# Last-block schedule: layer-1 matmuls spread over the second gram pass, with the matching ReLUs moved to the tail of the scalar stream

A Trainium2 kernel in raw Bass, reviewed for correctness before it was run.

## The reference

~~~python
import numpy as np
import jax
import jax.numpy as jnp
def _softmax(x, axis=-1):
    return jax.nn.softmax(x, axis=axis)
def _gelu(x):
    return jax.nn.gelu(x, approximate=True)
def _silu(x):
    return jax.nn.silu(x)
def _sigmoid(x):
    return jax.nn.sigmoid(x)
def _layernorm(x, axis=-1, eps=1e-05):
    m = jnp.mean(x, axis=axis, keepdims=True)
    v = jnp.var(x, axis=axis, keepdims=True)
    return (x - m) / jnp.sqrt(v + eps)
def _scatter_add(tgt, idx, src, axis=0):
    return tgt.at[idx].add(src)
def _segment_sum(src, seg, n):
    return jax.ops.segment_sum(src, seg, n)
kernel_name = 'mk_dlrm_tower_d1_rec_r8_55c258'
def setup_inputs(seed: int=0):
    np.random.seed(seed)
    _w = jnp.asarray
    def _rec_inputs():
        import jax
        import jax.numpy as jnp
        _tk = jax.random.key(seed)
        ids = jnp.stack([jax.random.randint(jax.random.fold_in(_tk, 200 + f), (2048,), 0, v, jnp.int32) for f, v in enumerate([12500, 1250, 1000, 12500, 1250, 1250, 1000, 125000, 1000, 1000, 12500, 1000, 1250, 1000, 12500, 1000, 1250, 1000, 12500, 1000, 1000, 12500, 12500, 12500, 1250, 1250])], axis=1)
        tbl_0 = 0.05 * jax.random.normal(jax.random.fold_in(_tk, 500 + 0), (12500, 128), jnp.float32)
        tbl_1 = 0.05 * jax.random.normal(jax.random.fold_in(_tk, 500 + 1), (1250, 128), jnp.float32)
        tbl_2 = 0.05 * jax.random.normal(jax.random.fold_in(_tk, 500 + 2), (1000, 128), jnp.float32)
        tbl_3 = 0.05 * jax.random.normal(jax.random.fold_in(_tk, 500 + 3), (12500, 128), jnp.float32)
        tbl_4 = 0.05 * jax.random.normal(jax.random.fold_in(_tk, 500 + 4), (1250, 128), jnp.float32)
        tbl_5 = 0.05 * jax.random.normal(jax.random.fold_in(_tk, 500 + 5), (1250, 128), jnp.float32)
        tbl_6 = 0.05 * jax.random.normal(jax.random.fold_in(_tk, 500 + 6), (1000, 128), jnp.float32)
        tbl_7 = 0.05 * jax.random.normal(jax.random.fold_in(_tk, 500 + 7), (125000, 128), jnp.float32)
        tbl_8 = 0.05 * jax.random.normal(jax.random.fold_in(_tk, 500 + 8), (1000, 128), jnp.float32)
        tbl_9 = 0.05 * jax.random.normal(jax.random.fold_in(_tk, 500 + 9), (1000, 128), jnp.float32)
        tbl_10 = 0.05 * jax.random.normal(jax.random.fold_in(_tk, 500 + 10), (12500, 128), jnp.float32)
        tbl_11 = 0.05 * jax.random.normal(jax.random.fold_in(_tk, 500 + 11), (1000, 128), jnp.float32)
        tbl_12 = 0.05 * jax.random.normal(jax.random.fold_in(_tk, 500 + 12), (1250, 128), jnp.float32)
        tbl_13 = 0.05 * jax.random.normal(jax.random.fold_in(_tk, 500 + 13), (1000, 128), jnp.float32)
        tbl_14 = 0.05 * jax.random.normal(jax.random.fold_in(_tk, 500 + 14), (12500, 128), jnp.float32)
        tbl_15 = 0.05 * jax.random.normal(jax.random.fold_in(_tk, 500 + 15), (1000, 128), jnp.float32)
        tbl_16 = 0.05 * jax.random.normal(jax.random.fold_in(_tk, 500 + 16), (1250, 128), jnp.float32)
        tbl_17 = 0.05 * jax.random.normal(jax.random.fold_in(_tk, 500 + 17), (1000, 128), jnp.float32)
        tbl_18 = 0.05 * jax.random.normal(jax.random.fold_in(_tk, 500 + 18), (12500, 128), jnp.float32)
        tbl_19 = 0.05 * jax.random.normal(jax.random.fold_in(_tk, 500 + 19), (1000, 128), jnp.float32)
        tbl_20 = 0.05 * jax.random.normal(jax.random.fold_in(_tk, 500 + 20), (1000, 128), jnp.float32)
        tbl_21 = 0.05 * jax.random.normal(jax.random.fold_in(_tk, 500 + 21), (12500, 128), jnp.float32)
        tbl_22 = 0.05 * jax.random.normal(jax.random.fold_in(_tk, 500 + 22), (12500, 128), jnp.float32)
        tbl_23 = 0.05 * jax.random.normal(jax.random.fold_in(_tk, 500 + 23), (12500, 128), jnp.float32)
        tbl_24 = 0.05 * jax.random.normal(jax.random.fold_in(_tk, 500 + 24), (1250, 128), jnp.float32)
        tbl_25 = 0.05 * jax.random.normal(jax.random.fold_in(_tk, 500 + 25), (1250, 128), jnp.float32)
        _rk = jax.random.fold_in(_tk, 7)
        r_dense_features = -0.000520686 + 1.00062 * jax.random.normal(jax.random.fold_in(_rk, 101), (2048, 128), jnp.float32)
        W_top1 = 0.0405887 * jax.random.normal(jax.random.fold_in(_tk, 801), (607, 512), jnp.float32)
        W_top2 = 0.0441942 * jax.random.normal(jax.random.fold_in(_tk, 802), (512, 256), jnp.float32)
        W_top3 = 0.0625 * jax.random.normal(jax.random.fold_in(_tk, 803), (256, 1), jnp.float32)
        b_top1 = jnp.zeros((512,), jnp.float32)
        b_top2 = jnp.zeros((256,), jnp.float32)
        return (r_dense_features, ids, tbl_0, tbl_1, tbl_2, tbl_3, tbl_4, tbl_5, tbl_6, tbl_7, tbl_8, tbl_9, tbl_10, tbl_11, tbl_12, tbl_13, tbl_14, tbl_15, tbl_16, tbl_17, tbl_18, tbl_19, tbl_20, tbl_21, tbl_22, tbl_23, tbl_24, tbl_25, W_top1, b_top1, W_top2, b_top2, W_top3)
    r_dense_features, ids, tbl_0, tbl_1, tbl_2, tbl_3, tbl_4, tbl_5, tbl_6, tbl_7, tbl_8, tbl_9, tbl_10, tbl_11, tbl_12, tbl_13, tbl_14, tbl_15, tbl_16, tbl_17, tbl_18, tbl_19, tbl_20, tbl_21, tbl_22, tbl_23, tbl_24, tbl_25, W_top1, b_top1, W_top2, b_top2, W_top3 = _rec_inputs()
    def _L0_rec_setup():
        import jax, jax.numpy as jnp
        import numpy as np
        NUM_SPARSE = 26
        EMBED_DIM = 128
        BATCH = 2048
        key = jax.random.key(seed)
        k1, k2 = jax.random.split(key)
        dense_features = jax.random.normal(k1, (BATCH, EMBED_DIM), dtype=jnp.float32)
        sparse_features = jax.random.normal(k2, (BATCH, NUM_SPARSE, EMBED_DIM), dtype=jnp.float32)
        return {'dense_features': dense_features, 'sparse_features': sparse_features}
    _L0_rec_all = _L0_rec_setup()
    _L0_rec_in = {k: v for k, v in _L0_rec_all.items() if k in ()}
    del _L0_rec_all
    return {'r_dense_features': r_dense_features, 'ids': ids, 'tbl_0': tbl_0, 'tbl_1': tbl_1, 'tbl_2': tbl_2, 'tbl_3': tbl_3, 'tbl_4': tbl_4, 'tbl_5': tbl_5, 'tbl_6': tbl_6, 'tbl_7': tbl_7, 'tbl_8': tbl_8, 'tbl_9': tbl_9, 'tbl_10': tbl_10, 'tbl_11': tbl_11, 'tbl_12': tbl_12, 'tbl_13': tbl_13, 'tbl_14': tbl_14, 'tbl_15': tbl_15, 'tbl_16': tbl_16, 'tbl_17': tbl_17, 'tbl_18': tbl_18, 'tbl_19': tbl_19, 'tbl_20': tbl_20, 'tbl_21': tbl_21, 'tbl_22': tbl_22, 'tbl_23': tbl_23, 'tbl_24': tbl_24, 'tbl_25': tbl_25, 'W_top1': W_top1, 'b_top1': b_top1, 'W_top2': W_top2, 'b_top2': b_top2, 'W_top3': W_top3}
def reference(r_dense_features, ids, tbl_0, tbl_1, tbl_2, tbl_3, tbl_4, tbl_5, tbl_6, tbl_7, tbl_8, tbl_9, tbl_10, tbl_11, tbl_12, tbl_13, tbl_14, tbl_15, tbl_16, tbl_17, tbl_18, tbl_19, tbl_20, tbl_21, tbl_22, tbl_23, tbl_24, tbl_25, W_top1, b_top1, W_top2, b_top2, W_top3):
    import jax
    import jax.numpy as jnp
    def _L0_rec_ref(dense_features, sparse_features):
        import jax, jax.numpy as jnp
        import numpy as np
        NUM_SPARSE = 26
        EMBED_DIM = 128
        BATCH = 2048
        F = NUM_SPARSE + 1
        combined = jnp.concatenate([dense_features[:, None, :], sparse_features], axis=1)
        interactions = jnp.einsum('bfd,bgd->bfg', combined, combined)
        iu, ju = jnp.triu_indices(F, k=1)
        interactions_flat = interactions[:, iu, ju]
        return jnp.concatenate([dense_features, interactions_flat], axis=1)
    e = jnp.stack([tbl_0[ids[:, 0]], tbl_1[ids[:, 1]], tbl_2[ids[:, 2]], tbl_3[ids[:, 3]], tbl_4[ids[:, 4]], tbl_5[ids[:, 5]], tbl_6[ids[:, 6]], tbl_7[ids[:, 7]], tbl_8[ids[:, 8]], tbl_9[ids[:, 9]], tbl_10[ids[:, 10]], tbl_11[ids[:, 11]], tbl_12[ids[:, 12]], tbl_13[ids[:, 13]], tbl_14[ids[:, 14]], tbl_15[ids[:, 15]], tbl_16[ids[:, 16]], tbl_17[ids[:, 17]], tbl_18[ids[:, 18]], tbl_19[ids[:, 19]], tbl_20[ids[:, 20]], tbl_21[ids[:, 21]], tbl_22[ids[:, 22]], tbl_23[ids[:, 23]], tbl_24[ids[:, 24]], tbl_25[ids[:, 25]]], axis=1)
    z = _L0_rec_ref(r_dense_features, e)
    z = z.reshape(z.shape[0], -1)
    h = jnp.concatenate([z, r_dense_features], axis=1)
    h = jnp.maximum(h @ W_top1 + b_top1, 0.0)
    h = jnp.maximum(h @ W_top2 + b_top2, 0.0)
    y = h @ W_top3
    return y
_drawn_inputs = setup_inputs
def setup_inputs(seed=0):
    import zlib
    import numpy as np
    out = dict(_drawn_inputs(seed))
    spreads = {'b_top1': (0.0, 0.1), 'b_top2': (0.0, 0.1)}
    factors = {}
    for name, (base, spread) in spreads.items():
        noise = np.random.default_rng([zlib.crc32(name.encode()), seed]).standard_normal(out[name].shape)
        drawn = base * np.exp(spread * noise) if base else spread * noise
        out[name] = jnp.asarray(drawn.astype(out[name].dtype))
    for name, factor in factors.items():
        out[name] = (out[name] * factor).astype(out[name].dtype)
    return out
~~~

## The kernel before

This version passed the check below.

~~~python
import concourse.bass as bass
from concourse import mybir
from contextlib import ExitStack
F32 = mybir.dt.float32
F32R = mybir.dt.float32r
I32 = mybir.dt.int32
ALU = mybir.AluOpType
ACT = mybir.ActivationFunctionType
P = 128
TABLES = 26
FEATS = TABLES + 1
SELECTED = [2, 6, 8, 9, 11, 13]
GATHERED = [t for t in range(TABLES) if t not in SELECTED]
TILES = 16
BLOCKS = TILES // 2
N = 2 * P
SLOTS = 28
WIDE = 32
ROWS = 1 + len(GATHERED)
QUAD = 4
QUADS = -(-ROWS // QUAD)
SEL = len(SELECTED)
SEL_ROWS = 1000
CHUNK = 125
CHUNKS = SEL_ROWS // CHUNK
PAIRS = SEL // 2
ONE_HOTS = SEL * CHUNKS
RING = 16
GROUP = 4
BATCH = 4
BATCHES = P // (GROUP * BATCH)
COLS = SLOTS // GROUP
HALF = P // GROUP
H1, H2 = 512, 256
K1, K2 = H1 // P, H2 // P
KZ = COLS + 1
def dlrm(nc, x, ids, sel_ids, gathered_tables, selected_tables, w_dense, w_pairs, b1, w2, b2, w3, y):
    x_v = x.rearrange("(p t) d -> p t d", t=TILES)
    ids_v = ids.rearrange("(p t) f -> p t f", t=TILES)
    ctx = ExitStack()
    with ctx:
        def sb(name, shape, dt=F32):
            return ctx.enter_context(nc.sbuf_tensor(name, shape, dt))
        def pb(name, shape):
            return ctx.enter_context(nc.psum_tensor(name, shape, F32))
        def sem(name):
            return ctx.enter_context(nc.semaphore(name))
        idx = [sb(f"idx{i}", [P, TABLES], I32) for i in range(2)]
        rows = [sb(f"rows{i}", [P, ROWS, P]) for i in range(2)]
        et = sb("et", [P, 2, N, WIDE], F32R)
        table_hi = sb("table_hi", [CHUNK, SEL, CHUNKS, P], F32R)
        table_lo = sb("table_lo", [CHUNK, SEL, CHUNKS, P], F32R)
        sel_idx = sb("sel_idx", [CHUNK, SEL, N])
        first_row = sb("first_row", [CHUNK, 1])
        first_row_int = sb("first_row_int", [CHUNK, 1], I32)
        one_hot = sb("one_hot", [CHUNK, RING, N], F32R)
        w1 = sb("w1", [P, KZ + 1, H1])
        w2_sb = sb("w2_sb", [P, K1, H2])
        w3_sb = sb("w3_sb", [P, K2])
        b1_sb = sb("b1_sb", [P, K1])
        b2_sb = sb("b2_sb", [P, K2])
        y_sb = sb("y_sb", [P, TILES])
        ident = sb("ident", [P, P])
        work = sb("work", [P, SEL * CHUNKS * P])
        ends = [0]
        for size in (SLOTS * 2 * HALF, GROUP * KZ * 2 * HALF, K1 * N, K2 * N):
            ends.append(ends[-1] + size)
        assert QUADS == 6 and PAIRS % 2 == 1 and ends[-1] <= SEL * CHUNKS * P
        gram = work[:, ends[0]:ends[1]].rearrange("p (g s) -> p g s", g=SLOTS)
        pairs = work[:, ends[1]:ends[2]].rearrange("p (i c s) -> p i c s", i=GROUP, c=KZ)
        h1 = work[:, ends[2]:ends[3]].rearrange("p (k n) -> p k n", k=K1)
        h2 = work[:, ends[3]:ends[4]].rearrange("p (k t b) -> p k t b", k=K2, t=2)
        ps_t = [pb(f"ps_t{i}", [P, QUAD, P]) for i in range(2)]
        ps_g = [pb(f"ps_g{i}", [P, BATCH, N]) for i in range(2)]
        ps_m = pb("ps_m", [P, K1, N])
        ps_2 = ps_m[:, 0:K2, :]
        ps_y = ps_m[:, K2, 0:2]
        weights_in = sem("weights_in")
        w1_ready = sem("w1_ready")
        ident_ready = sem("ident_ready")
        zeros_ready = sem("zeros_ready")
        first_row_ready = sem("first_row_ready")
        tables_in = [sem(f"tables_in{i}") for i in range(SEL)]
        tables_hi_ready = sem("tables_hi_ready")
        tables_ready = sem("tables_ready")
        idx_in = [sem(f"idx_in{i}") for i in range(2)]
        x_in = [sem(f"x_in{i}") for i in range(2)]
        gathered = [[sem(f"gathered{i}_{q}") for q in range(QUADS)] for i in range(2)]
        sel_idx_in = sem("sel_idx_in")
        sel_idx_ready = sem("sel_idx_ready")
        one_hot_ready = sem("one_hot_ready")
        one_hot_used = sem("one_hot_used")
        sel_hi = sem("sel_hi")
        sel_lo = sem("sel_lo")
        transposed = sem("transposed")
        et_hi = sem("et_hi")
        et_lo = sem("et_lo")
        gram_ready = sem("gram_ready")
        gram_half = sem("gram_half")
        gram_out = sem("gram_out")
        dense_ready = sem("dense_ready")
        pairs_in = [sem(f"pairs_in{i}") for i in range(GROUP)]
        MOVES = 16 * (GROUP - 1)
        kept = sem("kept")
        last_strip_in = sem("last_strip_in")
        layer1 = sem("layer1")
        h1_ready = sem("h1_ready")
        layer2 = sem("layer2")
        h2_ready = sem("h2_ready")
        layer3 = sem("layer3")
        y_ready = sem("y_ready")
        y_out = sem("y_out")
        def quad_bank(q):
            if q in (0, QUADS - 1):
                return ps_t[q == 0][:, :, :]
            i, half = divmod(q - 1, 2)
            return ps_g[i][:, :, :].rearrange("p s c -> p (s c)")[:, 512 * half:512 * (half + 1)].rearrange(
                "p (q b) -> p q b", q=QUAD)
        def quad(q):
            return range(QUAD * q, min(QUAD * q + QUAD, ROWS))
        def quad_slots(part, par, q):
            return et[:, part, P * par:P * (par + 1), QUAD * q:QUAD * q + len(quad(q))].rearrange("p b f -> p f b")
        def sel_slots(part, k):
            return et[:, part, :, ROWS + 2 * k:ROWS + 2 * k + 2].rearrange("p b f -> p f b")
        def sel_bank(k):
            return ps_t[k % 2][:, :, :].rearrange("p q b -> p (q b)").rearrange("p (f b) -> p f b", f=2)
        def raw_table(i):
            return work[0:CHUNK, CHUNKS * P * i:CHUNKS * P * (i + 1)].rearrange("p (c d) -> p c d", c=CHUNKS)
        def gram_strip(par, m, i):
            s0 = HALF * par + BATCH * m
            return gram[32 * i:32 * i + 32, :, s0:s0 + BATCH].rearrange("p g s -> p s g")
        def diagonal(part, m, i):
            c = SLOTS * (GROUP * part + i)
            return ps_g[m % 2][32 * i:32 * i + 32, :, c:c + SLOTS]
        def strip_columns(i, j):
            return gram[32 * i:32 * i + 32, COLS * j:COLS * (j + 1), :]
        def move_strip(engine, n, i, arrived):
            engine.wait_ge(gram_out, 2 * BATCHES * (n + 1))
            for j in range(GROUP):
                if j != i:
                    engine.dma_start(pairs[32 * j:32 * j + 32, i, 0:COLS, :], strip_columns(i, j)).then_inc(arrived, 16)
        block = ctx.enter_context(nc.Block())
        @block.sync
        def _(sp):
            def load_tile(par, tile):
                sp.dma_start(idx[par][:, :], ids_v[:, bass.ds(tile, 1), :].rearrange("p t f -> p (t f)")).then_inc(idx_in[par], 16)
                sp.dma_start(rows[par][:, 0, :], x_v[:, bass.ds(tile, 1), :].rearrange("p t d -> p (t d)")).then_inc(x_in[par], 16)
            def load_sel_idx(n):
                src = sel_ids[bass.ds(n, 1), :, :].rearrange("n f b -> n (f b)").broadcast_to([CHUNK, SEL * N])
                sp.dma_start(sel_idx[:, :, :].bitcast(I32), src.rearrange("p (f b) -> p f b", f=SEL)).then_inc(sel_idx_in, 16)
            load_sel_idx(0)
            load_tile(0, 0)
            for i in range(SEL):
                sp.dma_start(raw_table(i), selected_tables[i].rearrange("(p c) d -> p c d", p=CHUNK)).then_inc(tables_in[i], 16)
            load_tile(1, 1)
            sp.dma_start(w1[:, 0:COLS, :], w_pairs).then_inc(weights_in, 16)
            sp.dma_start(w1[:, COLS:KZ + 1, :], w_dense).then_inc(weights_in, 16)
            sp.dma_start(w2_sb[:, :, :], w2.rearrange("(k p) n -> p k n", p=P)).then_inc(weights_in, 16)
            sp.dma_start(b1_sb[:, :], b1).then_inc(weights_in, 16)
            sp.dma_start(b2_sb[:, :], b2).then_inc(weights_in, 16)
            sp.dma_start(w3_sb[:, :], w3).then_inc(weights_in, 16)
            with sp.Fori(0, BLOCKS - 1) as n:
                sp.wait_ge(one_hot_ready, ONE_HOTS * (n + 1))
                load_sel_idx(n + 1)
                for par in range(2):
                    sp.wait_ge(transposed, QUADS * (2 * n + par + 1))
                    load_tile(par, 2 * n + 2 + par)
                for i in range(GROUP):
                    move_strip(sp, n, i, pairs_in[i])
            for i in range(GROUP - 1):
                move_strip(sp, BLOCKS - 1, i, pairs_in[i])
            sp.wait_ge(y_ready, BLOCKS + 1)
            sp.dma_start(y.rearrange("(p t) o -> p (t o)", t=TILES), y_sb[:, :]).then_inc(y_out, 16)
            sp.wait_ge(y_out, 16)
        @block.gpsimd
        def _(pool):
            pool.memset(ident[:, :], 0.0).then_inc(ident_ready, 1)
            pool.wait_ge(ident_ready, 1)
            pool.affine_select(out=ident[:, :], in_=ident[:, :], compare_op=ALU.not_equal, fill=1.0,
                               base=0, pattern=[[-1, P]], channel_multiplier=1).then_inc(ident_ready, 1)
            pool.iota(first_row_int[:, :], pattern=[[1, 1]], base=0, channel_multiplier=-CHUNKS).then_inc(first_row_ready, 1)
            def gather_tile(par, uses, freed):
                pool.wait_ge(idx_in[par], 16 * uses)
                pool.nop(nofuse=True)
                for q in range(QUADS):
                    if freed is not None:
                        pool.wait_ge(transposed, freed + q + 1)
                        pool.nop(nofuse=True)
                    for f in quad(q):
                        if f:
                            table = GATHERED[f - 1]
                            pool.indirect_dma_start(
                                rows[par][:, f, :], None, gathered_tables[f - 1],
                                bass.IndirectOffsetOnAxis(idx[par][:, table:table + 1], 0)).then_inc(gathered[par][q], 16)
            for par in range(2):
                gather_tile(par, 1, None)
            with pool.Fori(0, BLOCKS - 1) as m:
                for par in range(2):
                    gather_tile(par, m + 2, QUADS * (2 * m + par))
            move_strip(pool, BLOCKS - 1, GROUP - 1, last_strip_in)
        @block.tensor
        def _(pe):
            def select(n, start, end, first=False):
                for c in range(start, end):
                    k, f = c // (2 * CHUNKS), c // CHUNKS
                    if first and c % CHUNKS == 0:
                        pe.wait_ge(tables_ready, f + 1)
                    if k >= 2 and c % (2 * CHUNKS) == 0:
                        pe.wait_ge(sel_lo, PAIRS * n + k - 1)
                    pe.wait_ge(one_hot_ready, ONE_HOTS * n + c + 1)
                    out = sel_bank(k)[:, f % 2, :]
                    nc.tensor.matmul(out, table_hi[:, f, c % CHUNKS, :], one_hot[:, c % RING, :],
                                     start=(c % CHUNKS == 0), stop=False)
                    nc.tensor.matmul(out, table_lo[:, f, c % CHUNKS, :], one_hot[:, c % RING, :],
                                     start=False, stop=(c % CHUNKS == CHUNKS - 1)).then_inc(one_hot_used, 1)
            def transpose_quad(n, par, q, later):
                if q == 0:
                    pe.wait_ge(x_in[par], 16 * (n + 1))
                pe.wait_ge(gathered[par][q], 16 * (len(quad(q)) - (q == 0)) * (n + 1))
                if par == 0 and q in (0, QUADS - 1):
                    pe.wait_ge(sel_lo, PAIRS * n + (PAIRS - 1 if q == 0 else PAIRS))
                if (par or later) and q in (1, 3):
                    pe.wait_ge(gram_out, BATCHES * (2 * n + par) - 1 + q // 2)
                for f in quad(q):
                    last = nc.tensor.transpose(quad_bank(q)[:, f % QUAD, :], rows[par][:, f, :], ident[:, :])
                last.then_inc(transposed, 1)
            def gram_batch(n, par, m):
                if m == 0:
                    pe.wait_ge(et_lo, QUADS * (2 * n + par + 1))
                if m >= 2:
                    pe.wait_ge(gram_out, BATCHES * (2 * n + par) + m - 1)
                for s in range(BATCH):
                    b = P * par + GROUP * (BATCH * m + s)
                    last = nc.tensor.matmul(
                        ps_g[m % 2][:, s, 0:2 * GROUP * SLOTS].rearrange("p (a b f) -> p a b f", a=2, b=GROUP),
                        et[:, 0, b:b + GROUP, :].rearrange("p b f -> p (b f)"),
                        et[:, :, b:b + GROUP, 0:SLOTS], start=True, stop=True)
                last.then_inc(gram_ready, 1)
            def layer_1(n, start, end, last=False):
                for i in range(start, end):
                    h, k = divmod(i, KZ)
                    if i == 0:
                        for strip in range(GROUP - last):
                            pe.wait_ge(pairs_in[strip], MOVES * (n + 1))
                        if last:
                            pe.wait_ge(last_strip_in, MOVES)
                        pe.wait_ge(kept, GROUP * (n + 1))
                        pe.wait_ge(dense_ready, n + 1)
                    if i == K1 // 2 * KZ:
                        pe.wait_ge(y_ready, n + 1)
                    product = nc.tensor.matmul(ps_m[:, h, :], w1[:, k, P * h:P * h + P], pairs[:, :, k, :],
                                            start=(k == 0), stop=(k == KZ - 1))
                    if k == KZ - 1 and h % 2:
                        product.then_inc(layer1, 1)
            def layer_2(n, start, end):
                for i in range(start, end):
                    h, k = divmod(i, K1)
                    if i == 0:
                        pe.wait_ge(h1_ready, K1 * (n + 1))
                    last = nc.tensor.matmul(ps_2[:, h, :], w2_sb[:, k, P * h:P * h + P], h1[:, k, :],
                                            start=(k == 0), stop=(k == K1 - 1))
                if end == K1 * K2:
                    last.then_inc(layer2, 1)
            def layer_3(n):
                pe.wait_ge(h2_ready, K2 * (n + 1))
                for t in range(2):
                    for k in range(K2):
                        last = nc.tensor.matmul(ps_y[:, t:t + 1], h2[:, k, t, :], w3_sb[:, k:k + 1],
                                                start=(k == 0), stop=(k == K2 - 1))
                last.then_inc(layer3, 1)
            def block_step(n, mlp, more):
                select(n, 2 * CHUNKS, ONE_HOTS, not mlp)
                plan = [0, 0, 0, 2, 4, 4] + [1] * BATCHES + [3, 3, 3, 1, 1, 3]
                ends = [sum(plan[:i + 1]) for i in range(len(plan))]
                for i, end in enumerate(ends):
                    if i < QUADS:
                        transpose_quad(n, 0, i, mlp)
                    elif i < QUADS + BATCHES:
                        gram_batch(n, 0, i - QUADS)
                    else:
                        transpose_quad(n, 1, i - QUADS - BATCHES, mlp)
                    if mlp:
                        layer_1(n - 1, end - plan[i], end)
                ahead = (0, 4, 8, 2 * CHUNKS)
                for m in range(BATCHES):
                    gram_batch(n, 1, m)
                    if mlp and 1 <= m <= 4:
                        layer_2(n - 1, 2 * m - 2, 2 * m)
                    if more and m >= 5:
                        first, end = ahead[m - 5:m - 3]
                        select(n + 1, first, end)
                if mlp:
                    layer_3(n - 1)
            pe.wait_ge(ident_ready, 2)
            pe.wait_ge(zeros_ready, 1)
            select(0, 0, 2 * CHUNKS, True)
            block_step(0, False, True)
            pe.wait_ge(w1_ready, 1)
            pe.wait_ge(weights_in, 6 * 16)
            with pe.Fori(1, BLOCKS - 1) as n:
                block_step(n, True, True)
            block_step(BLOCKS - 1, True, False)
            layer_1(BLOCKS - 1, 0, K1 * KZ, True)
            layer_2(BLOCKS - 1, 0, K1 * K2)
            layer_3(BLOCKS - 1)
        @block.scalar
        def _(act):
            def shift_sel_idx(n, f):
                act.wait_ge(sel_idx_in, 16 * (n + 1))
                nc.scalar.activation(sel_idx[:, f, :], sel_idx[:, f, :].bitcast(I32), ACT.Identity,
                                     bias=first_row[:, 0:1]).then_inc(sel_idx_ready, 1)
            def round_selected(n, k):
                act.wait_ge(one_hot_used, ONE_HOTS * n + 2 * CHUNKS * (k + 1))
                nc.scalar.copy(sel_slots(0, k), sel_bank(k)).then_inc(sel_hi, 1)
            def round_tile(n, par, more=False):
                for q in range(QUADS):
                    act.wait_ge(transposed, QUADS * (2 * n + par) + q + 1)
                    nc.scalar.copy(quad_slots(0, par, q), quad_bank(q)[:, 0:len(quad(q)), :]).then_inc(et_hi, 1)
                    if more and q < SEL - 2:
                        shift_sel_idx(n + 1, 2 + q)
            def halve_gram(n, par, m):
                act.wait_ge(gram_ready, BATCHES * (2 * n + par) + m + 1)
                for i in range(GROUP):
                    nc.scalar.mul(gram_strip(par, m, i), diagonal(0, m, i), 0.5).then_inc(gram_half, 1)
            def keep_strips(n):
                act.wait_ge(gram_out, 2 * BATCHES * (n + 1))
                for i in range(GROUP):
                    nc.scalar.copy(pairs[32 * i:32 * i + 32, i, 0:COLS, :], strip_columns(i, i)).then_inc(kept, 1)
            def relu_1(n, bank):
                act.wait_ge(layer1, K1 // 2 * n + bank + 1)
                for h in (2 * bank, 2 * bank + 1):
                    nc.scalar.activation(h1[:, h, :], ps_m[:, h, :], ACT.Relu, bias=b1_sb[:, h:h + 1]).then_inc(h1_ready, 1)
            def relu_2(n):
                act.wait_ge(layer2, n + 1)
                for h in range(K2):
                    nc.scalar.activation(h2[:, h, :, :].rearrange("p t (s i) -> p i t s", i=GROUP),
                                         ps_2[:, h, :].rearrange("p (i t s) -> p i t s", i=GROUP, t=2),
                                         ACT.Relu, bias=b2_sb[:, h:h + 1]).then_inc(h2_ready, 1)
            def block_step(n, mlp, more):
                round_selected(n, 0)
                if mlp:
                    keep_strips(n - 1)
                round_selected(n, 1)
                round_selected(n, 2)
                if mlp:
                    act.wait_ge(dense_ready, n)
                round_tile(n, 0)
                if mlp:
                    for i in range(GROUP):
                        act.wait_ge(pairs_in[i], MOVES * n)
                for m in range(BATCHES):
                    halve_gram(n, 0, m)
                    if more and m in (4, 7):
                        shift_sel_idx(n + 1, (m - 4) // 3)
                    if mlp and m == 6:
                        relu_1(n - 1, 0)
                round_tile(n, 1, more)
                if mlp:
                    relu_1(n - 1, 1)
                for m in range(BATCHES):
                    halve_gram(n, 1, m)
                    if mlp and m == 6:
                        relu_2(n - 1)
            act.wait_ge(first_row_ready, 2)
            for i in range(SEL):
                shift_sel_idx(0, i)
                act.wait_ge(tables_in[i], 16)
                nc.scalar.copy(table_hi[:, i, :, :], raw_table(i)).then_inc(tables_hi_ready, 1)
            block_step(0, False, True)
            act.wait_ge(weights_in, 6 * 16)
            with act.Fori(1, BLOCKS - 1) as n:
                block_step(n, True, True)
            block_step(BLOCKS - 1, True, False)
            keep_strips(BLOCKS - 1)
            relu_1(BLOCKS - 1, 0)
            relu_1(BLOCKS - 1, 1)
            relu_2(BLOCKS - 1)
        @block.vector
        def _(dve):
            def rest_of_selected(n, k):
                dve.wait_ge(sel_hi, PAIRS * n + k + 1)
                nc.vector.tensor_tensor(sel_slots(1, k), sel_bank(k), sel_slots(0, k).bitcast(F32),
                                        ALU.subtract).then_inc(sel_lo, 1)
            LATER = 12
            def make_one_hots(n, start, end, first=False):
                for c in range(start, end):
                    if c % CHUNKS == 0:
                        dve.wait_ge(sel_idx_ready, SEL * n + c // CHUNKS + 1)
                    if not first:
                        dve.wait_ge(one_hot_used, ONE_HOTS * n + c - RING + 1)
                    nc.vector.tensor_scalar(one_hot[:, c % RING, :], sel_idx[:, c // CHUNKS, :],
                                            float(c % CHUNKS), None, ALU.is_equal).then_inc(one_hot_ready, 1)
                    k = (c - LATER + 1) // (2 * CHUNKS) - 1
                    if k >= 0 and (c - LATER + 1) % (2 * CHUNKS) == 0:
                        rest_of_selected(n, k)
            def rest_of_quad(n, par, q):
                dve.wait_ge(et_hi, QUADS * (2 * n + par) + q + 1)
                nc.vector.tensor_tensor(quad_slots(1, par, q), quad_bank(q)[:, 0:len(quad(q)), :],
                                        quad_slots(0, par, q).bitcast(F32), ALU.subtract).then_inc(et_lo, 1)
            def empty_gram(n, par, m):
                for i in range(GROUP):
                    dve.wait_ge(gram_half, GROUP * (BATCHES * (2 * n + par) + m) + i + 1)
                    last = nc.vector.tensor_tensor(gram_strip(par, m, i), diagonal(1, m, i), gram_strip(par, m, i), ALU.add)
                last.then_inc(gram_out, 1)
            def add_dense(n):
                def slot_0(part):
                    return et[:, part, :, 0].rearrange("p (t s i) -> p i t s", t=2, i=GROUP).bitcast(F32)
                nc.vector.tensor_tensor(pairs[:, :, COLS, :].rearrange("p i (t s) -> p i t s", t=2),
                                        slot_0(0), slot_0(1), ALU.add).then_inc(dense_ready, 1)
            def keep_y(n):
                dve.wait_ge(layer3, n + 1)
                nc.vector.tensor_copy(y_sb[:, bass.ds(2 * n, 2)], ps_y).then_inc(y_ready, 1)
            def block_step(n, mlp, more):
                make_one_hots(n, 2 * RING, ONE_HOTS)
                rest_of_selected(n, PAIRS - 1)
                for q in range(QUADS):
                    rest_of_quad(n, 0, q)
                for m in range(BATCHES):
                    empty_gram(n, 0, m)
                for q in range(QUADS):
                    rest_of_quad(n, 1, q)
                    if more and q < 3:
                        make_one_hots(n + 1, RING * q // 3, RING * (q + 1) // 3)
                for m in range(BATCHES):
                    empty_gram(n, 1, m)
                if more:
                    make_one_hots(n + 1, RING, 2 * RING)
                add_dense(n)
                if mlp:
                    keep_y(n - 1)
            nc.vector.memset(et[:, :, :, FEATS:WIDE].rearrange("p a b f -> p (a b) f").bitcast(F32), 0.0).then_inc(zeros_ready, 1)
            nc.vector.memset(y_sb[:, :], 0.0).then_inc(y_ready, 1)
            dve.wait_ge(first_row_ready, 1)
            nc.vector.tensor_copy(first_row[:, :], first_row_int[:, :]).then_inc(first_row_ready, 1)
            for i in range(SEL):
                dve.wait_ge(tables_hi_ready, i + 1)
                nc.vector.tensor_tensor(table_lo[:, i, :, :], raw_table(i), table_hi[:, i, :, :].bitcast(F32),
                                        ALU.subtract).then_inc(tables_ready, 1)
                if i < 2:
                    make_one_hots(0, CHUNKS * i, CHUNKS * (i + 1), True)
            make_one_hots(0, RING, 2 * RING)
            block_step(0, False, True)
            dve.wait_ge(weights_in, 6 * 16)
            nc.vector.tensor_tensor(w1[:, COLS, :], w1[:, COLS, :], w1[:, KZ, :], ALU.add).then_inc(w1_ready, 1)
            with dve.Fori(1, BLOCKS - 1) as n:
                block_step(n, True, True)
            block_step(BLOCKS - 1, True, False)
            keep_y(BLOCKS - 1)
def kernel(**inputs):
    import numpy as np
    import concourse.bacc as bacc
    from concourse.bass_utils import run_bass_kernel_spmd
    nc = bacc.Bacc("TRN2", target_bir_lowering=False, num_devices=1)
    w_top1 = np.asarray(inputs["W_top1"])
    a, b = np.triu_indices(FEATS, k=1)
    slot = np.array([0] + [1 + (GATHERED + SELECTED).index(t) for t in range(TABLES)])
    w_pairs = np.zeros((P, COLS, H1), w_top1.dtype)
    for f, g in ((slot[a], slot[b]), (slot[b], slot[a])):
        w_pairs[32 * (g // COLS) + f, g % COLS] = w_top1[P:P + len(a)]
    ids = np.asarray(inputs["ids"]).reshape(P, BLOCKS, 2, TABLES)
    arrays = {
        "x": inputs["r_dense_features"], "ids": inputs["ids"], "w_pairs": w_pairs,
        "sel_ids": ids[:, :, :, SELECTED].transpose(1, 3, 2, 0).reshape(BLOCKS, SEL, N),
        "w_dense": np.stack([w_top1[0:P], w_top1[P + len(a):]], axis=1),
        "b1": np.asarray(inputs["b_top1"]).reshape(K1, P).T, "w2": inputs["W_top2"],
        "b2": np.asarray(inputs["b_top2"]).reshape(K2, P).T,
        "w3": np.asarray(inputs["W_top3"]).reshape(K2, P).T,
    }
    arrays.update({f"tbl_{i}": inputs[f"tbl_{i}"] for i in range(TABLES)})
    arrays = {k: np.ascontiguousarray(v) for k, v in arrays.items()}
    ap = {k: nc.dram_tensor(k, v.shape, mybir.dt.from_np(v.dtype), kind="ExternalInput").ap() for k, v in arrays.items()}
    y = nc.dram_tensor("y", (TILES * P, 1), F32, kind="ExternalOutput").ap()
    dlrm(nc, ap["x"], ap["ids"], ap["sel_ids"], [ap[f"tbl_{i}"] for i in GATHERED],
         [ap[f"tbl_{i}"] for i in SELECTED], ap["w_dense"], ap["w_pairs"],
         ap["b1"], ap["w2"], ap["b2"], ap["w3"], y)
    return run_bass_kernel_spmd(nc, [arrays], core_ids=[0]).results[0]["y"]
~~~

## The change

In the last block there is no next block whose selection matmuls can fill the tensor engine between the gram batches of the second tile. The change holds back part of layer 1 of the previous block. It issues one such matmul after each gram batch, then finishes layers 1, 2 and 3 of that block once the gram batches are done. On the scalar engine, `relu_1(…, 1)` and `relu_2` of that block move behind `keep_strips`, so the gram drain and the strip moves of the last block start sooner.

~~~diff
--- before.py
+++ after.py
@@ -269,9 +269,9 @@
                                                 start=(k == 0), stop=(k == K2 - 1))
                 last.then_inc(layer3, 1)
             def block_step(n, mlp, more):
                 select(n, 2 * CHUNKS, ONE_HOTS, not mlp)
-                plan = [0, 0, 0, 2, 4, 4] + [1] * BATCHES + [3, 3, 3, 1, 1, 3]
+                plan = [0, 0, 0, 2, 4, 4] + [1] * BATCHES + ([3, 3, 3, 1, 1, 3] if more else [0] * QUADS)
                 ends = [sum(plan[:i + 1]) for i in range(len(plan))]
                 for i, end in enumerate(ends):
                     if i < QUADS:
                         transpose_quad(n, 0, i, mlp)
@@ -281,15 +281,21 @@
                         transpose_quad(n, 1, i - QUADS - BATCHES, mlp)
                     if mlp:
                         layer_1(n - 1, end - plan[i], end)
                 ahead = (0, 4, 8, 2 * CHUNKS)
+                done = ends[-1]
                 for m in range(BATCHES):
                     gram_batch(n, 1, m)
-                    if mlp and 1 <= m <= 4:
+                    if not more:
+                        layer_1(n - 1, done + m, done + m + 1)
+                    elif mlp and 1 <= m <= 4:
                         layer_2(n - 1, 2 * m - 2, 2 * m)
                     if more and m >= 5:
                         first, end = ahead[m - 5:m - 3]
                         select(n + 1, first, end)
+                if not more:
+                    layer_1(n - 1, done + BATCHES, K1 * KZ)
+                    layer_2(n - 1, 0, K1 * K2)
                 if mlp:
                     layer_3(n - 1)
             pe.wait_ge(ident_ready, 2)
             pe.wait_ge(zeros_ready, 1)
@@ -354,13 +360,13 @@
                         shift_sel_idx(n + 1, (m - 4) // 3)
                     if mlp and m == 6:
                         relu_1(n - 1, 0)
                 round_tile(n, 1, more)
-                if mlp:
+                if mlp and more:
                     relu_1(n - 1, 1)
                 for m in range(BATCHES):
                     halve_gram(n, 1, m)
-                    if mlp and m == 6:
+                    if mlp and more and m == 6:
                         relu_2(n - 1)
             act.wait_ge(first_row_ready, 2)
             for i in range(SEL):
                 shift_sel_idx(0, i)
@@ -371,8 +377,10 @@
             with act.Fori(1, BLOCKS - 1) as n:
                 block_step(n, True, True)
             block_step(BLOCKS - 1, True, False)
             keep_strips(BLOCKS - 1)
+            relu_1(BLOCKS - 2, 1)
+            relu_2(BLOCKS - 2)
             relu_1(BLOCKS - 1, 0)
             relu_1(BLOCKS - 1, 1)
             relu_2(BLOCKS - 1)
         @block.vector
~~~

## The check

The check is the build for the chip, then a run in the instruction-level simulator with its race detector on. The run must end, and the outputs must be finite and agree with the reference within bounds. The ways it can end:

A. it passes
B. a data race: two accesses to the same memory (SBUF, PSUM or DRAM) that nothing orders, a PSUM bank conflict among them
C. a semaphore race: a wait that different increments can meet, or an increment or clear that is not ordered with a wait and can change what the wait sees
D. deadlock or hang: instructions wait on each other for ever, whether the build finds the cycle, the simulator stops, or the run times out
E. NaN or inf turns up in an output or on the way
F. wrong values: finite, but they differ from the reference by more than the check allows
G. a read of memory that was never written or still holds another tile's data, or an access out of bounds
H. the build refuses the kernel: no space, an operand or instruction that the hardware rules do not allow, or a check of the builder such as low-precision accumulation
I. the chip stops the program with an error

## The review, before the run

Only the call with `more=False` changes, that is block 7. Block 0 has `more=True`, so the `not more` arms never run with `mlp=False`.

**Counts.** The plan for block 7 is 10 + 8 + 0, so `done = 18`. The loop `layer_1(n - 1, done + m, done + m + 1)` covers i = 18..25, and `layer_1(n - 1, done + BATCHES, K1 * KZ)` covers 26..31. All 32 matmuls are issued once and in order. `layer1` is still incremented at i = 15 and i = 31, giving 13 and 14 for block 6. Those match the waits of `relu_1(6, 0)` and `relu_1(6, 1)`.

**Deadlock.** `keep_strips(7)` waits for `gram_out` 128, which needs gram batches, halvings and adds. After it, `relu_1(6, 1)` needs i = 31, which has no wait of its own. `layer_2(6)` then gets `h1_ready` 28, `relu_2(6)` gets `layer2` 7, and `layer_3(6)` gets `h2_ready` 14. `keep_y(6)` follows and lets `layer_1(7)` pass i = 16. No cycle.

**PSUM `ps_m`.** i = 16 still waits for `y_ready` 7 before bank 1 is written. `layer_2(6)` writes bank 0 after all four ReLU reads. `layer_3(6)` writes bank 1 after `h2_ready`. `layer_1(7)` follows `layer_3(6)` on the same engine. Safe.

**`h1`, `h2`.** `relu_1(7, 0)` waits for `layer1` 15, issued after `layer_2(6)`. `relu_2(7)` waits for `layer2` 8, issued after `layer_3(6)`. Safe.

**`gram`.** Block 7 halvings still follow the `pairs_in` waits and `keep_strips(6)`. Unchanged.

**`pairs`, the place that deserves the least trust.** It is one buffer, without a second copy. Its readers are `pairs[:, :, k, :]` in `layer_1`. Its writers are `keep_strips` on ScalarE, `move_strip` DMAs from SP and Pool, and `add_dense` on VectorE.

No semaphore says that `layer_1(n - 1)` has finished reading before block n writes. The old order was implicit. All 32 matmuls preceded `gram_batch(n, 1, 0)` on the tensor engine, so any wait for the second tile's `gram_out` also covered them. `keep_strips` and `move_strip` wait for `gram_out` at `2 * BATCHES * (n + 1)`, and `add_dense` follows the last `empty_gram`.

In block 7 that order is lost for part of the reads:
- The final gram increment comes from `gram_batch(7, 1, 7)`. Matmuls i = 25..31 (h = 3, k = 1..7) are issued after it.
- `gram_ready` 128 lets ScalarE halve, VectorE add, and `gram_out` reach 128 without any of those seven.
- `keep_strips(7)` then writes `pairs[32 * i:32 * i + 32, i, 0:COLS, :]`, and the DMAs write the other strips, while k = 1..6 are still to be read.
- `add_dense(7)` writes `pairs[:, :, COLS, :]`, which i = 31 reads as k = 7.
- The one wait tied to i = 31 is in `relu_1(6, 1)`, which the change places after `keep_strips(7)`. SP, Pool and VectorE have no such wait before their writes.

The overlap is also likely in time. Seven fp32 matmuls of 256 columns plausibly outlast four 112-element halvings and adds. `add_dense(7)` could then replace block 6's dense column before i = 31 reads it. Without a detector, hidden columns 384..511 of block 6 would mix two blocks' data. A detector reports the unordered write and read first.

Shapes, dtypes, tile sizes and initialisation are untouched. Nothing new is read unwritten, and the build sees the same instructions in another order.

Chances: A 4%, B 89%, C 1%, D 1%, E 0%, F 4%, G 0%, H 1%, I 0%.

Forecast: B

## The result

The version failed with a data race.

~~~text
RaceCondition: Single-core race (core 0)
WRITE(work) without proper synchronization with prior op READ(work) which is PE instruction #1912, but this WRITE is only synchronized with PE instructions through #1905.
Prior Instruction I-1601 :  PE Matmult out=[dt.float32@ps_m_set+768:[[1024, 128], [1, 256]]] in=[dt.float32@work_set+2240:[[6144, 128], [512, 4], [1, 64]], dt.float32@w1_set+3968:[[4608, 128], [1, 128]]] start_tensor_calc=False stop_tensor_calc=True tile_size=(128, 128) tile_position=(0, 0)  update:S[layer1]++1
Current Instruction I-3353 : DVE TensorTensor out=[dt.float32@work_set+2240:[[6144, 128], [512, 4], [1, 64]]] in=[dt.float32@et_set:[[16384, 128], [32, 4], [128, 64]], dt.float32@et_set+8192:[[16384, 128], [32, 4], [128, 64]]] op=AluOpType.add  update:S[dense_ready]++1
~~~

## The repair

A later version passed the same check. Against the failing version:

~~~diff
--- before.py
+++ after.py
@@ -69,12 +69,17 @@
         gram = work[:, ends[0]:ends[1]].rearrange("p (g s) -> p g s", g=SLOTS)
         pairs = work[:, ends[1]:ends[2]].rearrange("p (i c s) -> p i c s", i=GROUP, c=KZ)
         h1 = work[:, ends[2]:ends[3]].rearrange("p (k n) -> p k n", k=K1)
+        last_pairs = rows[0][:, :, :].rearrange("p f d -> p (f d)")[:, 0:2 * GROUP * KZ * HALF].rearrange(
+            "p (t i c s) -> p t i c s", t=2, i=GROUP, c=KZ)
         h2 = work[:, ends[3]:ends[4]].rearrange("p (k t b) -> p k t b", k=K2, t=2)
         ps_t = [pb(f"ps_t{i}", [P, QUAD, P]) for i in range(2)]
         ps_g = [pb(f"ps_g{i}", [P, BATCH, N]) for i in range(2)]
         ps_m = pb("ps_m", [P, K1, N])
         ps_2 = ps_m[:, 0:K2, :]
         ps_y = ps_m[:, K2, 0:2]
+        last_bank = [ps_t[0][:, 0, :], ps_t[1][:, 0, :], ps_g[0][:, 0, 0:P], ps_g[0][:, 2, 0:P],
+                     ps_g[1][:, 0, 0:P], ps_g[1][:, 2, 0:P], ps_m[:, 0, 0:P], ps_m[:, 2, 0:P]]
+        last_y = ps_g[1][:, 0, 0:2]
         weights_in = sem("weights_in")
         w1_ready = sem("w1_ready")
         ident_ready = sem("ident_ready")
@@ -102,7 +107,14 @@
         pairs_in = [sem(f"pairs_in{i}") for i in range(GROUP)]
         MOVES = 16 * (GROUP - 1)
         kept = sem("kept")
+        last_pairs_in = [sem(f"last_pairs_in{t}") for t in range(2)]
         last_strip_in = sem("last_strip_in")
+        last_kept = sem("last_kept")
+        last_dense = sem("last_dense")
+        last_layer1 = sem("last_layer1")
+        last_h1 = sem("last_h1")
+        last_layer2 = sem("last_layer2")
+        last_h2 = sem("last_h2")
         layer1 = sem("layer1")
         h1_ready = sem("h1_ready")
         layer2 = sem("layer2")
@@ -139,6 +151,12 @@
             for j in range(GROUP):
                 if j != i:
                     engine.dma_start(pairs[32 * j:32 * j + 32, i, 0:COLS, :], strip_columns(i, j)).then_inc(arrived, 16)
+        def move_last_strip(engine, t, i, arrived):
+            engine.wait_ge(gram_out, BATCHES * (2 * BLOCKS - 1 + t))
+            for j in range(GROUP):
+                if j != i:
+                    engine.dma_start(last_pairs[32 * j:32 * j + 32, t, i, 0:COLS, :],
+                                     strip_columns(i, j)[:, :, HALF * t:HALF * (t + 1)]).then_inc(arrived, 16)
         block = ctx.enter_context(nc.Block())
         @block.sync
         def _(sp):
@@ -167,8 +185,9 @@
                     load_tile(par, 2 * n + 2 + par)
                 for i in range(GROUP):
                     move_strip(sp, n, i, pairs_in[i])
-            for i in range(GROUP - 1):
-                move_strip(sp, BLOCKS - 1, i, pairs_in[i])
+            for t in range(2):
+                for i in range(GROUP - t):
+                    move_last_strip(sp, t, i, last_pairs_in[t])
             sp.wait_ge(y_ready, BLOCKS + 1)
             sp.dma_start(y.rearrange("(p t) o -> p (t o)", t=TILES), y_sb[:, :]).then_inc(y_out, 16)
             sp.wait_ge(y_out, 16)
@@ -197,7 +216,7 @@
             with pool.Fori(0, BLOCKS - 1) as m:
                 for par in range(2):
                     gather_tile(par, m + 2, QUADS * (2 * m + par))
-            move_strip(pool, BLOCKS - 1, GROUP - 1, last_strip_in)
+            move_last_strip(pool, 1, GROUP - 1, last_strip_in)
         @block.tensor
         def _(pe):
             def select(n, start, end, first=False):
@@ -236,14 +255,12 @@
                         et[:, 0, b:b + GROUP, :].rearrange("p b f -> p (b f)"),
                         et[:, :, b:b + GROUP, 0:SLOTS], start=True, stop=True)
                 last.then_inc(gram_ready, 1)
-            def layer_1(n, start, end, last=False):
+            def layer_1(n, start, end):
                 for i in range(start, end):
                     h, k = divmod(i, KZ)
                     if i == 0:
-                        for strip in range(GROUP - last):
+                        for strip in range(GROUP):
                             pe.wait_ge(pairs_in[strip], MOVES * (n + 1))
-                        if last:
-                            pe.wait_ge(last_strip_in, MOVES)
                         pe.wait_ge(kept, GROUP * (n + 1))
                         pe.wait_ge(dense_ready, n + 1)
                     if i == K1 // 2 * KZ:
@@ -268,6 +285,33 @@
                         last = nc.tensor.matmul(ps_y[:, t:t + 1], h2[:, k, t, :], w3_sb[:, k:k + 1],
                                                 start=(k == 0), stop=(k == K2 - 1))
                 last.then_inc(layer3, 1)
+            def last_layer_1(t):
+                pe.wait_ge(last_pairs_in[t], MOVES * (GROUP - t))
+                if t == 1:
+                    pe.wait_ge(last_strip_in, MOVES)
+                    pe.wait_ge(y_ready, BLOCKS)
+                pe.wait_ge(last_kept, GROUP * (t + 1))
+                pe.wait_ge(last_dense, t + 1)
+                for h in range(K1):
+                    for k in range(KZ):
+                        product = nc.tensor.matmul(last_bank[K1 * t + h], w1[:, k, P * h:P * h + P], last_pairs[:, t, :, k, :],
+                                                   start=(k == 0), stop=(k == KZ - 1))
+                    product.then_inc(last_layer1, 1)
+            def last_layer_2(t):
+                for h in range(K2):
+                    for k in range(K1):
+                        if h == 0:
+                            pe.wait_ge(last_h1, max(K2 * (t + 1), K1 * t + k + 1))
+                        product = nc.tensor.matmul(last_bank[K2 * t + h], w2_sb[:, k, P * h:P * h + P],
+                                                   h1[:, k, P * t:P * (t + 1)], start=(k == 0), stop=(k == K1 - 1))
+                    product.then_inc(last_layer2, 1)
+            def last_layer_3(t):
+                for k in range(K2):
+                    pe.wait_ge(last_h2, K2 * t + k + 1)
+                    product = nc.tensor.matmul(last_y[:, t:t + 1], h2[:, k, t, :], w3_sb[:, k:k + 1],
+                                               start=(k == 0), stop=(k == K2 - 1))
+                if t == 1:
+                    product.then_inc(layer3, 1)
             def block_step(n, mlp, more):
                 select(n, 2 * CHUNKS, ONE_HOTS, not mlp)
                 plan = [0, 0, 0, 2, 4, 4] + [1] * BATCHES + ([3, 3, 3, 1, 1, 3] if more else [0] * QUADS)
@@ -306,9 +350,12 @@
             with pe.Fori(1, BLOCKS - 1) as n:
                 block_step(n, True, True)
             block_step(BLOCKS - 1, True, False)
-            layer_1(BLOCKS - 1, 0, K1 * KZ, True)
-            layer_2(BLOCKS - 1, 0, K1 * K2)
-            layer_3(BLOCKS - 1)
+            for t in range(2):
+                last_layer_1(t)
+            for t in range(2):
+                last_layer_2(t)
+            for t in range(2):
+                last_layer_3(t)
         @block.scalar
         def _(act):
             def shift_sel_idx(n, f):
@@ -377,12 +424,24 @@
             with act.Fori(1, BLOCKS - 1) as n:
                 block_step(n, True, True)
             block_step(BLOCKS - 1, True, False)
-            keep_strips(BLOCKS - 1)
+            for t in range(2):
+                act.wait_ge(gram_out, BATCHES * (2 * BLOCKS - 1 + t))
+                for i in range(GROUP):
+                    nc.scalar.copy(last_pairs[32 * i:32 * i + 32, t, i, 0:COLS, :],
+                                   strip_columns(i, i)[:, :, HALF * t:HALF * (t + 1)]).then_inc(last_kept, 1)
             relu_1(BLOCKS - 2, 1)
             relu_2(BLOCKS - 2)
-            relu_1(BLOCKS - 1, 0)
-            relu_1(BLOCKS - 1, 1)
-            relu_2(BLOCKS - 1)
+            for t in range(2):
+                for h in range(K1):
+                    act.wait_ge(last_layer1, K1 * t + h + 1)
+                    nc.scalar.activation(h1[:, h, P * t:P * (t + 1)], last_bank[K1 * t + h],
+                                         ACT.Relu, bias=b1_sb[:, h:h + 1]).then_inc(last_h1, 1)
+            for t in range(2):
+                for h in range(K2):
+                    act.wait_ge(last_layer2, K2 * t + h + 1)
+                    nc.scalar.activation(h2[:, h, t, :].rearrange("p (s i) -> p i s", i=GROUP),
+                                         last_bank[K2 * t + h].rearrange("p (i s) -> p i s", i=GROUP),
+                                         ACT.Relu, bias=b2_sb[:, h:h + 1]).then_inc(last_h2, 1)
         @block.vector
         def _(dve):
             def rest_of_selected(n, k):
@@ -415,9 +474,11 @@
                     return et[:, part, :, 0].rearrange("p (t s i) -> p i t s", t=2, i=GROUP).bitcast(F32)
                 nc.vector.tensor_tensor(pairs[:, :, COLS, :].rearrange("p i (t s) -> p i t s", t=2),
                                         slot_0(0), slot_0(1), ALU.add).then_inc(dense_ready, 1)
-            def keep_y(n):
+            def last_slot_0(part, t):
+                return et[:, part, P * t:P * (t + 1), 0].rearrange("p (s i) -> p i s", i=GROUP).bitcast(F32)
+            def keep_y(n, bank):
                 dve.wait_ge(layer3, n + 1)
-                nc.vector.tensor_copy(y_sb[:, bass.ds(2 * n, 2)], ps_y).then_inc(y_ready, 1)
+                nc.vector.tensor_copy(y_sb[:, bass.ds(2 * n, 2)], bank).then_inc(y_ready, 1)
             def block_step(n, mlp, more):
                 make_one_hots(n, 2 * RING, ONE_HOTS)
                 rest_of_selected(n, PAIRS - 1)
@@ -433,9 +494,14 @@
                     empty_gram(n, 1, m)
                 if more:
                     make_one_hots(n + 1, RING, 2 * RING)
-                add_dense(n)
+                if more:
+                    add_dense(n)
+                else:
+                    for t in range(2):
+                        nc.vector.tensor_tensor(last_pairs[:, t, :, COLS, :], last_slot_0(0, t), last_slot_0(1, t),
+                                                ALU.add).then_inc(last_dense, 1)
                 if mlp:
-                    keep_y(n - 1)
+                    keep_y(n - 1, ps_y)
             nc.vector.memset(et[:, :, :, FEATS:WIDE].rearrange("p a b f -> p (a b) f").bitcast(F32), 0.0).then_inc(zeros_ready, 1)
             nc.vector.memset(y_sb[:, :], 0.0).then_inc(y_ready, 1)
             dve.wait_ge(first_row_ready, 1)
@@ -453,7 +519,7 @@
             with dve.Fori(1, BLOCKS - 1) as n:
                 block_step(n, True, True)
             block_step(BLOCKS - 1, True, False)
-            keep_y(BLOCKS - 1)
+            keep_y(BLOCKS - 1, last_y)
 def kernel(**inputs):
     import numpy as np
     import concourse.bacc as bacc
~~~

## Which parts matter

Each of these was run through the same check:

- only the part of the repair at lines 72 to 78 (from `h2 = work[:, ends[3]:ends[4]].rearrange("p (k t b) -> p k t b", k=K2, `) of the failing version: failed with a data race, as before
- the repair without its part at lines 170 to 239 (from `for i in range(GROUP - 1):`) of the failing version: failed with a data race, as before
- the repair without its part at lines 418 to 456 (from `def keep_y(n):`) of the failing version: failed with a data race, as before

## Why

**The two accesses.** The tool's addresses name both lines. `gram` takes 28 * 2 * 32 = 1792 elements, so `pairs` starts at 1792 in `work`. Its column `COLS` = 7 starts at 1792 + 7 * 64 = 2240.

The write is therefore `add_dense`, into `pairs[:, :, COLS, :]`. The read takes the same region with `w1_set+3968` = 7 * 512 + 384, so k = 7 and h = 3. That is i = 31 of `layer_1`, which also carries the `layer1` increment shown.

Only in block 7 can i = 31 be unfinished when a later `add_dense` runs. The pair is `layer_1(6)` against `add_dense(7)`.

**What ordered them before.** At least two things did, and the change removed these in block 7:
- The old plan summed to 10 + 8 + 14 = 32, so all 32 matmuls were issued before `gram_batch(n, 1, 0)`.
- ScalarE ran `relu_1(n - 1, 1)`, which waits for the second `layer1` increment, before the halvings of the second tile.

**The order now.** The plan gives 18, the loop issues i = 18..25 one per gram batch, and `layer_1(n - 1, done + BATCHES, K1 * KZ)` issues 26..31. Seven matmuls, i = 25..31, follow the last matmul of `gram_batch(7, 1, 7)` with no wait between.

That last gram matmul raises `gram_ready`. ScalarE halves, VectorE adds, and `add_dense(7)` is next on VectorE. Nothing on that path covers the seven.

The tool's 1912 − 1905 = 7 fits exactly, with #1905 as that last gram matmul if each matmul counts once. The first wait that needs the i = 31 increment sits in `relu_1(BLOCKS - 2, 1)`, now behind `keep_strips(BLOCKS - 1)`.

By the code, `keep_strips(7)` and the `move_strip` DMAs have the same gap against i = 25..30, which read k = 1..6. Their own wait is for `gram_out` 128, which does not cover those reads. The printed message does not show these pairs.

**The repair.** It removes the conflicting writes. Block 7's strips and dense column go to `last_pairs`, a view of `rows[0]`, so `pairs` stays intact while `layer_1(6)` finishes. This is a cure and does not merely silence the check. The view needs 2048 of 2688 elements. `rows[0]` is free because its last transposes precede the gram batches that the writers wait for.

The runs bear on three points:
- The declarations alone still race, so naming the buffer is not enough.
- Without the part at 418 to 456, VectorE keeps `add_dense(7)` into `pairs`, and a data race is reported again, its accesses not printed.
- Without the part at 170 to 239, SP and Pool keep moving strips into `pairs`, and a race returns. This points to the DMA writes as a second conflict, though the access reported there is not printed.

The ScalarE copies into `last_pairs`, in place of `keep_strips(7)`, are needed by the same reading, but were not run apart. The new layer-1 code must read `last_pairs`. Its split into two halves, the spread over `last_bank`, and the separate `last_h1` and `last_h2` counts do not act on this race as read. No run isolates them.

A smaller cure would make VectorE, ScalarE, SP and Pool each wait for `layer1` 14 before block 7's writes to `pairs` (not run).

**Unsettled.** No run shows whether the write would overtake the read in time.

## On a chip

It can do harm: the Trainium skill's architecture overview says the engines run independently and that unsynchronised access to the same memory is a real hazard. If a block 7 write lands early, layer 1 of block 6 reads the new data for hidden columns 384..511 and gives finite wrong results with no error. This rests on that page and the code; whether the timing makes it happen is not shown.

## The review in hindsight

The review was right, and named the exact pair: "`add_dense(7)` writes `pairs[:, :, COLS, :]`, which i = 31 reads as k = 7." The deciding step was to ask which matmuls are issued after the last gram increment, and to count i = 25..31 against the `gram_out` wait. The tool's gap of seven instructions agrees.

One statement is inaccurate: "No semaphore says that `layer_1(n - 1)` has finished reading before block n writes." The `layer1` increment at i = 31 marks the end of that reading. In the old code `relu_1(n - 1, 1)` waited for it before `halve_gram(n, 1, 0)`, so every later `gram_out` was ordered behind it. The review credits the old safety to tensor-engine issue order alone. It notes the moved ReLU wait later, without saying that this move removed a second guard.

The sentence that seven fp32 matmuls "plausibly outlast" the halvings and adds is a guess about time. No run or tool message shown settles it, and the race does not need it.

## What to carry to other kernels

When matmuls are moved later on an engine's queue, list the buffers they read and find what each next writer of those buffers waits for. A wait on some other work orders the writer behind the reads only if the reads are sure to be done when that work signals. Check also a wait that is moved with the code, since it may have ordered more than its own consumer. Count every writer, the DMAs included: here the repair without its VectorE part, and the repair without its DMA part, each still raced.
